# A change to a kernel

A Trainium2 kernel in raw Bass. Each change is traced through the code before it is run; then its result is given, and at the end why.

## The inputs

From the reference program:

~~~python
kernel_name = 'mk_seq_postln_d1_jaxref_r4_0025b4'
~~~

The reference program's inputs, by name, type and shape:

~~~text
L0_attn_tokens: float32 [8, 1024, 256]
L0_attn_qkv_w: float32 [768, 256]
L0_attn_qkv_b: float32 [768]
L0_attn_out_w: float32 [256, 256]
L0_attn_out_b: float32 [256]
L0_ffn_w_gate: float32 [704, 256]
L0_ffn_w_up: float32 [704, 256]
L0_ffn_w_down: float32 [256, 704]
~~~

## The kernel

This version passes the check below. Parts that the changes do not touch are left out, as marked.

~~~python
from contextlib import ExitStack
import concourse.bass as bass
from concourse import mybir
ALU = mybir.AluOpType
ACT = mybir.ActivationFunctionType
AX_X = mybir.AxisListType.X
F32 = mybir.dt.float32
F16 = mybir.dt.float16
F32R = mybir.dt.float32r
I32 = mybir.dt.int32
P = 128
FP4_BLOCK = 16
EXPONENT = 0x7F800000
SNAP = 1.5 * 2.0 ** 22
BELOW = 1.0 - 2.0 ** -24
QK_SCALE = 1024.0
LN_EPS = 1e-5
def attention_and_fp4_ffn(nc, x, xT, qkv_wT, qkv_b, out_wT, out_b, gate_up_w, down_w,
                          rope_cos, rope_sin, identity, out):
    D, TOKENS = xT.shape
    SEQ = rope_cos.shape[0]
    HD = rope_cos.shape[1]
    H = D // HD
    I = down_w.shape[1]
    DC = D // P
    IC = -(-I // P)
    HALF = I // 2
    KB = SEQ // P
    TILES = TOKENS // P
    PAIRS = H // 2
    GH = 4
    NQ = 512
    QH = SEQ // NQ
    UNITS = TILES
    assert (H // GH) * QH == KB and TOKENS // SEQ * KB == UNITS
    QN = 4 * HD
    NB_I, NB_D = I // FP4_BLOCK, D // FP4_BLOCK
    GU_TILES = 2 * I // P
    SM_SCALE = float(HD) ** -0.5 / QK_SCALE ** 2
    LAG = dict(xs=0, wg=0, wt=1, wd=GU_TILES, a1=1, a2=2, attn=KB + 2, post=KB + 3)
    LAG["c0"] = LAG["post"] + KB // QH - 1
    LAG["c1"], LAG["c2"], LAG["c3"], LAG["store"] = (LAG["c0"] + k for k in (1, 2, 2, 3))
    LAG["c3_late"], LAG["store_late"] = LAG["c3"] + 1, LAG["store"] + 1
    LATE = UNITS + LAG["attn"] - LAG["c3"]
    ITEMS = {s: (0, UNITS) for s in LAG} | dict(
        wg=(0, GU_TILES), wt=(0, GU_TILES), wd=(0, DC), c3=(0, LATE), store=(0, LATE),
        c3_late=(LATE, UNITS), store_late=(LATE, UNITS))
    assert LAG["wd"] + DC <= LAG["c1"]
    STEPS = UNITS + LAG["store_late"]
    def active(u):
        return frozenset(s for s, lag in LAG.items() if ITEMS[s][0] <= u - lag < ITEMS[s][1])
    def c3_item(u, on_):
        return u - LAG["c3"] if "c3" in on_ else u - LAG["c3_late"] if "c3_late" in on_ else None
    with ExitStack() as ctx:
        def sb(name, shape, dt=F32):
            return ctx.enter_context(nc.sbuf_tensor(name, shape, dt))
        def sem(name):
            return ctx.enter_context(nc.semaphore(name))
# ... lines 59 to 67 left out
        outb = sb("outb", [P, D])
        cosb = sb("cosb", [P, KB, HD])
        sinb = sb("sinb", [P, KB, HD])
        mhalf = sb("mhalf", [P, 1])
        ones = sb("ones", [P, 1])
        epsb = sb("epsb", [P, 1])
        xT_s = sb("xT_s", [P, DC, P])
        xT_hi, xT_lo = sb("xT_hi", [P, DC, P], F32R), sb("xT_lo", [P, DC, P], F32R)
        qk = sb("qk", [P, 2 * D])
        rot_c = sb("rot_c", [P, 2 * D])
        rot_s = sb("rot_s", [P, 2 * D])
        ssq = sb("ssq", [P, 2 * H])
        rnorm = sb("rnorm", [P, 2 * H])
        qkn = sb("qkn", [P, 2 * H, HD])
        qk16 = sb("qk16", [P, 2 * H, 4, HD], F16)
        kT = sb("kT", [P, 2 * PAIRS, SEQ], F16)
        qT = sb("qT", [P, 3 * PAIRS, NQ], F16)
        vbuf = sb("vbuf", [P, 2 * KB, D])
        vst = sb("vst", [P, KB, GH, 2 * HD])
        prob = sb("prob", [P, 2, GH, NQ])
        osb = sb("osb", [P, NQ])
        xb = sb("xb", [P, D])
        oraw = sb("oraw", [P, DC, P])
        osum = sb("osum", [P, DC, P])
        onT = sb("onT", [P, DC, P])
        x1 = sb("x1", [P, D])
        xq = sb("xq", [P, D])
        xqT_hi, xqT_lo = sb("xqT_hi", [P, DC, P], F32R), sb("xqT_lo", [P, DC, P], F32R)
        h = sb("h", [P, IC * P])
        hqT_hi, hqT_lo = sb("hqT_hi", [P, IC, P], F32R), sb("hqT_lo", [P, IC, P], F32R)
        y2 = sb("y2", [P, D])
        am = sb("am", [P, NB_I])
        sc = sb("sc", [P, NB_I])
        ri = sb("ri", [P, NB_I])
        xn = sb("xn", [P, I])
        ex = sb("ex", [P, I])
        carrier = sb("carrier", [P, 1])
        st1 = sb("st1", [P, 6])
        mv1 = sb("mv1", [P, 2])
        ve1 = sb("ve1", [P, 1])
        rs1 = sb("rs1", [P, 1])
        st2 = sb("st2", [P, 6])
        mv2 = sb("mv2", [P, 2])
        ve2 = sb("ve2", [P, 1])
        rs2 = sb("rs2", [P, 1])
        wqkv_in = prob[:].rearrange("p j h n -> p (j h n)")[:, 0:DC * 3 * D].rearrange("p (c n) -> p c n", c=DC)
        scores = ctx.enter_context(nc.psum_tensor("scores", [P, 2, 2, NQ], F32))
        pv = ctx.enter_context(nc.psum_tensor("pv", [P, NQ], F32))
        bank = [ctx.enter_context(nc.psum_tensor(f"bank{i}", [P, 512], F32)) for i in range(3)]
        BA, BC0, BC1 = bank
        oS = nc.dram_tensor("attn_outT", [TOKENS // SEQ * H * 2 * HD, SEQ], F32).ap()
        ORDER = {
            "vec_wg": [f"quant{i}" for i in range(9)],
            "vec_wd": [f"quant{i}" for i in range(9)],
            "pe_wg": ["wgu"],
            "pe_wd": ["wdna", "wdnb"],
            "act_wg": ["wgu"],
            "act_wd": ["wdna", "wdnb"],
            "pe_a1": ["qk", "v"],
            "pe_a2": ["qT", "kT"],
            "pe_sc": [f"s{j}{p}" for j in range(KB) for p in range(2)],
            "pe_pv": [f"o{j}" for j in range(KB)],
            "pe_c1": ["attn_out", "xT"],
            "pe_c2": ["g0", "u0", "g1", "u1", "hTa", "hTb"],
            "pe_c3": ["down"],
            "act_xs": ["hi"],
            "act_a1": ["square"],
            "act_a2": ["hi_q", "hi_k", "qT"],
            "act_exp": [f"e{j}{p}" for j in range(KB) for p in range(2)],
            "act_post": ["osb"],
            "act_c1": ["xqT"],
            "act_c2": ["th0", "th1", "hTa", "hTb"],
            "vec_xs": ["lo"],
            "vec_a1": ["qk", "v", "rot_s", "ssq", "clamp"],
            "vec_a2": ["norm", "kT"],
            "vec_wt": ["wgu"],
            "vec_wdt": ["wdna", "wdnb"],
            "vec_x1": ["lo"],
            "vec_h": ["lo_a", "lo_b"],
            "vec_c0": ["recip", "onT"],
            "vec_c1": ["y", "stats", "aggr", "x1"] + [f"quant{i}" for i in range(9)],
            "vec_c2": ["s0", "h0", "s1", "h1"] + [f"quant{i}" for i in range(9)],
            "vec_c3": ["y", "stats", "aggr", "out"],
            "pool_a1": ["rot_c", "rot", "rnorm"],
            "lo_a2": ["lo_q", "lo_k"],
            "pool_attn": ["v_head", "v_tail"],
            "pool_c1": ["xb", "veps", "rstd"],
            "pool_c2": ["x1res"],
            "pool_c3": ["veps", "rstd"],
        }
        S = {name: sem(name) for name in ORDER}
        def at(name, step, i):
            return len(ORDER[name]) * i + ORDER[name].index(step) + 1
        def first(i):
            return isinstance(i, int) and i == 0
        def wait(eng, name, step, i):
            if not isinstance(i, int) or i >= 0:
                eng.wait_ge(S[name], at(name, step, i))
        d_wqkv = sem("d_wqkv")
        d_const = sem("d_const")
        d_gu = sem("d_gu")
        d_down = sem("d_down")
        d_xT = sem("d_xT")
        d_x = sem("d_x")
        d_oraw = sem("d_oraw")
        d_osb = sem("d_osb")
        d_out = sem("d_out")
        su_vec, su_act, su_pool = sem("su_vec"), sem("su_act"), sem("su_pool")
        N_CONST = 6
        N_SU_POOL = 4
        N_ORAW = 2 * DC
        def k_columns(t):
            return kT[:, bass.ds(((t // KB) % 2) * PAIRS, PAIRS), bass.ds((t % KB) * P, P)]
        def q_columns(t):
            per_half = NQ // P
            return qT[:, bass.ds(((t // per_half) % 3) * PAIRS, PAIRS), bass.ds((t % per_half) * P, P)]
        def low_parts(eng, t):
            for which in range(2):
                wait(eng, "act_a2", f"hi_{'qk'[which]}", t)
                heads = slice(which * H, (which + 1) * H)
                dst = qk16[:, heads, 1::2, :] if which == 0 else qk16[:, heads, 2:4, :]
                hi = qk16[:, heads, 0::2, :] if which == 0 else qk16[:, heads, 0:2, :]
                eng.tensor_tensor(dst, qkn[:, heads, None, :].broadcast_to([P, H, 2, HD]), hi,
                                  ALU.subtract).then_inc(S["lo_a2"], 1)
        def transposed_qk(on_):
            return (BA[:] if "attn" in on_ else scores[:, 0, 0, :]).bitcast(F16)
        def squares(on_):
            return (qkn[:] if "attn" in on_ else h[:, 0:2 * D].rearrange("p (h d) -> p h d", d=HD))
        def v_bank(on_):
            return BA[:, 0:D] if "attn" in on_ else scores[:, 1, 0, 0:D]
        def tail(on_):
            return ("c2" in on_ or "c3_late" in on_) and "attn" not in on_
        def x1_copy(t, on_):
            return prob[:, 0, 3, bass.ds((t % 2) * D, D)] if tail(on_) else y2[:]
        def gate_up_banks(i, on_):
            return (scores[:, i, 0, 0:HALF], scores[:, i, 1, 0:HALF]) if tail(on_) else (BC0[:, 0:HALF], BC1[:, 0:HALF])
        def attn_out_bank(on_):
            return BA[:, 0:D] if tail(on_) else BC0[:, 0:D]
        def xT_bank(on_):
            return pv[:, 0:D] if tail(on_) else BC0[:, 0:D]
        block = ctx.enter_context(nc.Block())
        def steps(unit):
            for u in range(STEPS):
                unit(u, active(u))
        @block.sync
        def _(sp):
            sp.dma_start(wqkv_in, qkv_wT.rearrange("(c p) n -> p c n", p=P)).then_inc(d_wqkv, 16)
            for dst, src in ((ident[:], identity), (wout[:], out_wT.rearrange("(c p) n -> p c n", p=P)),
                             (qkvb[:], qkv_b.partition_broadcast(P)), (outb[:], out_b.partition_broadcast(P)),
                             (cosb[:], rope_cos.rearrange("(t p) d -> p t d", p=P)),
                             (sinb[:], rope_sin.rearrange("(t p) d -> p t d", p=P))):
                sp.dma_start(dst, src).then_inc(d_const, 16)
            def unit(u, on_):
                if "xs" in on_:
                    t = u - LAG["xs"]
                    wait(sp, "vec_xs", "lo", t - 1)
                    sp.dma_start(xT_s[:], xT[:, bass.ds(t * P, P)].rearrange("(c p) n -> p c n", p=P))\
                      .then_inc(d_xT, 16)
                for stage in ("store", "store_late"):
                    if stage in on_:
                        t = u - LAG[stage]
                        wait(sp, "vec_c3", "out", t)
                        sp.dma_start(out[bass.ds(t * P, P), :], y2[:]).then_inc(d_out, 16)
                if "wg" in on_:
                    t = u - LAG["wg"]
                    wait(sp, "vec_wg", "quant8", t - 1)
                    sp.dma_start(x1[:], gate_up_w[bass.ds(t * P, P), :]).then_inc(d_gu, 16)
                if "wd" in on_:
                    t = u - LAG["wd"]
                    wait(sp, "pe_wd", "wdnb", t - 1)
                    sp.dma_start(h[:, 0:I], down_w[bass.ds(t * P, P), :]).then_inc(d_down, 16)
                if "post" in on_:
                    a = u - LAG["post"]
                    wait(sp, "act_post", "osb", a)
                    row = ((a // KB) * (H // GH) + a % (H // GH)) * (GH * 2 * HD)
                    col = ((a // (H // GH)) % QH) * NQ
                    sp.dma_start(oS[bass.ds(row, P), bass.ds(col, NQ)], osb[:]).then_inc(d_osb, 16)
                if "c0" in on_:
                    t = u - LAG["c0"]
                    wait(sp, "vec_c0", "onT", t - 1)
                    sp.wait_ge(d_osb, (t // (KB // QH)) * (16 * (KB // QH)) + 16 * (KB // QH))
                    head = oS[:, bass.ds((t % KB) * P, P)].rearrange("(c h r) n -> c h r n", h=PAIRS, r=2 * HD)
                    for c in range(DC):
                        group = bass.ds((t // KB) * DC + c, 1)
                        sp.dma_start(oraw[:, c, :], head[group, :, 0:HD, :]).then_inc(d_oraw, 16)
                        sp.dma_start(osum[:, c, :], head[group, :, HD:2 * HD, :]).then_inc(d_oraw, 16)
                    wait(sp, "vec_c1", "y", t - 1)
                    sp.dma_start(xb[:], x[bass.ds(t * P, P), :]).then_inc(d_x, 16)
            steps(unit)
            sp.wait_ge(d_out, 16 * TILES)
            sp.wait_ge(d_osb, 16 * UNITS)
        @block.tensor
        def _(pe):
            pe.wait_ge(d_const, 16 * N_CONST)
            pe.wait_ge(su_vec, 3)
            def unit(u, on_):
                ta1, ta2 = u - LAG["a1"], u - LAG["a2"]
                a = u - LAG["attn"]
                tc1, tc2, t3 = u - LAG["c1"], u - LAG["c2"], c3_item(u, on_)
                k_pair = ((a // KB) % 2) * PAIRS + (a % (H // GH)) * 2
                q_pair = ((a // (H // GH)) % 3) * PAIRS + (a % (H // GH)) * 2
                def score(j):
                    if j == 0:
                        wait(pe, "vec_a2", "kT", (a // KB) * KB + KB - 1)
                        wait(pe, "act_a2", "qT", (a // (H // GH)) * (NQ // P) + NQ // P - 1)
                    for p in range(2):
                        wait(pe, "act_exp", f"e{(j - 1) % KB}{p}", a if j else a - 1)
                        for ab in range(2):
                            rows = slice(ab * QN, (ab + 1) * QN)
                            last = pe.matmul(scores[:, p, ab, :], kT[rows, k_pair + p, j * P:(j + 1) * P],
                                             qT[rows, q_pair + p, :], start=True, stop=True,
                                             tile_position=(ab * QN, 0))
                        last.then_inc(S["pe_sc"], 1)
                def output(j, a):
                    if j == 0:
                        wait(pe, "pool_attn", "v_head", a)
                        wait(pe, "act_post", "osb", a - 1)
                    if j == KB - 1:
                        wait(pe, "pool_attn", "v_tail", a)
                    wait(pe, "act_exp", f"e{j}1", a)
                    for hh in range(GH):
                        r = 2 * HD * hh
                        last = pe.matmul(pv[r:r + 2 * HD, :], vst[:, j, hh, :], prob[:, j % 2, hh, :],
                                         start=j == 0, stop=j == KB - 1, tile_position=(0, r))
                    last.then_inc(S["pe_pv"], 1)
                def project(out_, lhsT, rhs, s, chunks):
                    for c in range(chunks):
                        last = pe.matmul(out_, lhsT[:, c, :], rhs[:, c, :], start=c == 0, stop=c == chunks - 1)
                    last.then_inc(S[s], 1)
                def project_parts(out_, lhsT, rhs, cols, s, chunks=DC):
                    for c in range(chunks):
                        for l, w in ((0, 0), (1, 0), (0, 1)):
                            last = pe.matmul(out_, lhsT[l][:, c, :], rhs[w][:, c, cols],
                                             start=(c, l, w) == (0, 0, 0), stop=(c, l, w) == (chunks - 1, 0, 1))
                    last.then_inc(S[s], 1)
# ... lines 303 to 318 left out
                def h_transposes():
                    wait(pe, "vec_c2", "quant8", tc2)
                    wait(pe, "vec_c3", "y", tc2 - 1)
                    for c in range(4):
                        last = pe.transpose(BC1[:, c * P:(c + 1) * P], h[:, c * P:(c + 1) * P], ident[:])
                    last.then_inc(S["pe_c2"], 1)
                    if "c1" in on_ and not tail(on_):
                        wait(pe, "vec_c1", "y", tc1)
                    for c in range(4, IC):
                        last = pe.transpose(BC0[:, (c - 4) * P:(c - 3) * P], h[:, c * P:(c + 1) * P], ident[:])
                    last.then_inc(S["pe_c2"], 1)
                def qk_transposes(which):
                    if which == 0:
# ... lines 332 to 334 left out
                        if "a1" in on_ and "attn" in on_:
                            wait(pe, "vec_a1", "v", ta1)
                    else:
                        wait(pe, "act_a2", "qT", ta2)
                    flat = qk16[:].rearrange("p h f d -> p (h f d)")
                    view = transposed_qk(on_)
                    for p in range(PAIRS):
                        c = (which * PAIRS + p) * P
                        last = pe.transpose(view[:, p * P:(p + 1) * P], flat[:, c:c + P], ident16[:])
                    last.then_inc(S["pe_a2"], 1)
                def gate_up_transposed():
                    t = u - LAG["wt"]
                    wait(pe, "vec_wg", "quant8", t)
                    wait(pe, "vec_wt", "wgu", t - 1)
                    for c in range(DC):
                        last = pe.transpose(BC0[:, c * P:(c + 1) * P], xq[:, c * P:(c + 1) * P], ident[:])
                    last.then_inc(S["pe_wg"], 1)
                def down_transposed():
                    t = u - LAG["wd"]
                    wait(pe, "vec_wd", "quant8", t)
                    wait(pe, "vec_wt", "wgu", GU_TILES - 1)
                    wait(pe, "vec_wdt", "wdnb", t - 1)
                    for c in range(4):
                        last = pe.transpose(BC0[:, c * P:(c + 1) * P], h[:, c * P:(c + 1) * P], ident[:])
                    last.then_inc(S["pe_wd"], 1)
                    for c in range(4, IC):
                        last = pe.transpose(BC1[:, (c - 4) * P:(c - 3) * P], h[:, c * P:(c + 1) * P], ident[:])
                    last.then_inc(S["pe_wd"], 1)
                def aux(slot):
                    if slot == 6 and "wd" in on_:
                        down_transposed()
                    if slot in (0, 1) and "c2" in on_:
                        gate_up(slot)
                    if slot == 2 and "a1" in on_:
                        wait(pe, "vec_xs", "lo", ta1)
                        wait(pe, "vec_a1", "v", ta1 - 1)
                        if "attn" in on_:
                            wait(pe, "vec_a2", "kT", ta2 - 1)
# ... lines 373 to 375 left out
                    if slot == 3 and "a1" in on_:
                        if "attn" in on_:
                            wait(pe, "vec_a1", "qk", ta1)
                        project_parts(v_bank(on_), (xT_hi, xT_lo), (wqkv_hi, wqkv_lo), slice(2 * D, 3 * D), "pe_a1")
                    if slot == 4 and "c1" in on_:
                        if first(tc1):
                            wait(pe, "vec_wdt", "wdnb", DC - 1)
                        wait(pe, "vec_c0", "onT", tc1)
                        if tail(on_):
                            wait(pe, "vec_c1", "y", tc1 - 1)
# ... lines 386 to 417 left out
        def _(act):
            act.wait_ge(d_wqkv, 16)
            act.activation(wqkv_hi[:], wqkv_in, ACT.Copy).then_inc(su_act, 1)
            def unit(u, on_):
# ... lines 422 to 424 left out
                def exps(j):
                    if "attn" not in on_:
                        return
                    wait(act, "pe_pv", f"o{(j - 2) % KB}", a if j >= 2 else a - 1)
                    for p in range(2):
                        wait(act, "pe_sc", f"s{j}{p}", a)
                        act.activation(prob[:, j % 2, 2 * p:2 * p + 2, :], scores[:, p, :, :], ACT.Exp,
                                       scale=SM_SCALE).then_inc(S["act_exp"], 1)
                def tanh(i):
                    if "c2" in on_:
                        wait(act, "pe_c2", f"g{i}", tc2)
                        wait(act, "pe_c2", "hTb", tc2 - 1)
                        act.activation(h[:, i * HALF:(i + 1) * HALF], gate_up_banks(i, on_)[0], ACT.Tanh, scale=0.5)\
                           .then_inc(S["act_c2"], 1)
                def xq_hi():
                    if "c1" in on_:
                        wait(act, "pe_c1", "xT", tc1)
                        wait(act, "pe_c2", "u1", tc1 - 1)
                        act.activation(xqT_hi[:], xT_bank(on_).rearrange("p (c n) -> p c n", c=DC), ACT.Copy)\
                           .then_inc(S["act_c1"], 1)
                exps(0)
                tanh(0)
                if "post" in on_:
                    wait(act, "pe_pv", f"o{KB - 1}", ap)
                    if not isinstance(ap, int) or ap > 0:
                        act.wait_ge(d_osb, 16 * ap)
                    act.activation(osb[:], pv[:], ACT.Copy).then_inc(S["act_post"], 1)
                exps(1)
                tanh(1)
                if "a2" in on_:
                    wait(act, "vec_a2", "norm", ta2)
                    wait(act, "pe_a2", "kT", ta2 - 1)
                    for which in range(2):
                        heads = slice(which * H, (which + 1) * H)
                        dst = qk16[:, heads, 0::2, :] if which == 0 else qk16[:, heads, 0:2, :]
                        act.activation(dst, qkn[:, heads, None, :].broadcast_to([P, H, 2, HD]), ACT.Copy)\
                           .then_inc(S["act_a2"], 1)
                exps(2)
# ... lines 463 to 474 left out
                if "a1" in on_:
                    wait(act, "vec_a1", "qk", ta1)
                    if "attn" in on_:
                        wait(act, "lo_a2", "lo_k", ta1 - 1)
                    act.activation(squares(on_), qk[:].rearrange("p (h d) -> p h d", d=HD), ACT.Square)\
                       .then_inc(S["act_a1"], 1)
                exps(4)
                if "a2" in on_:
                    wait(act, "pe_a2", "qT", ta2)
                    if ta2 % (NQ // P) == 0:
                        wait(act, "pe_sc", f"s{KB - 1}1", (ta2 // (NQ // P) - 2) * (H // GH) - 1)
                    act.activation(q_columns(ta2), transposed_qk(on_).rearrange("p (h n) -> p h n", h=PAIRS), ACT.Copy)\
                       .then_inc(S["act_a2"], 1)
                exps(5)
# ... lines 489 to 497 left out
                exps(6)
                if "wd" in on_:
                    t = u - LAG["wd"]
                    wait(act, "pe_wd", "wdna", t)
                    act.activation(wdn_hi[:, 0:4, bass.ds(t * P, P)],
# ... lines 503 to 512 left out
        def _(dve):
            def quantize(src, n, dst, floor, chain, part, scratch=(xn, ex, am, sc, ri)):
                xn, ex, am, sc, ri = scratch
                nb = n // FP4_BLOCK
                blocks = lambda t: t.rearrange("p (b k) -> p b k", k=FP4_BLOCK)
                wide = lambda t: t[:, 0:nb, None].broadcast_to([P, nb, FP4_BLOCK])
                v, e = xn[:, 0:n], ex[:, 0:n]
                ops = [
                    lambda: dve.tensor_reduce(am[:, 0:nb], blocks(src), AX_X, ALU.max, apply_absolute_value=True),
                    lambda: dve.tensor_scalar(sc[:, 0:nb], am[:, 0:nb], 1.0 / 6.0, floor, ALU.mult, ALU.max),
                    lambda: dve.reciprocal(ri[:, 0:nb], sc[:, 0:nb]),
                    lambda: dve.tensor_tensor(blocks(v), blocks(src), wide(ri), ALU.mult),
                    lambda: dve.tensor_scalar(e.bitcast(I32), v.bitcast(I32), EXPONENT, None, ALU.bitwise_and),
                    lambda: dve.tensor_scalar(e, e, 1.0, SNAP, ALU.max, ALU.mult),
                    lambda: dve.scalar_tensor_tensor(v, v, BELOW, e, ALU.mult, ALU.add),
                    lambda: dve.tensor_tensor(v, v, e, ALU.subtract),
                    lambda: dve.tensor_tensor(blocks(dst), blocks(v), wide(sc), ALU.mult),
                ]
                for k in part:
                    chain(ops[k])
# ... lines 533 to 539 left out
            def unit(u, on_):
                ta1, ta2 = u - LAG["a1"], u - LAG["a2"]
                a = u - LAG["attn"]
                tc0, tc1, tc2, t3 = u - LAG["c0"], u - LAG["c1"], u - LAG["c2"], c3_item(u, on_)
                def chained(name, i):
                    count = [0]
                    def chain(op, alone=False):
                        k = count[0]
                        if k:
                            wait(dve, name, ORDER[name][k - 1], i)
                        if alone:
                            dve.memset(carrier[:], 0.0)
                        op().then_inc(S[name], 1)
                        count[0] += 1
                    return chain
                c1, c2, c3 = chained("vec_c1", tc1), chained("vec_c2", tc2), chained("vec_c3", t3)
                def weight_tiles():
                    if "wg" in on_:
                        t = u - LAG["wg"]
                        wg = chained("vec_wg", t)
                        dve.wait_ge(d_gu, 16 * (t + 1))
                        wait(dve, "vec_wg", "quant8", t - 1)
                        quantize(x1[:], D, xq[:], 1e-12, wg, range(8))
                        wait(dve, "pe_wg", "wgu", t - 1)
                        quantize(x1[:], D, xq[:], 1e-12, wg, (8,))
                    if "wd" in on_:
                        t = u - LAG["wd"]
                        wd = chained("vec_wd", t)
                        dve.wait_ge(d_down, 16 * (t + 1))
                        wait(dve, "vec_wg", "quant8", GU_TILES - 1)
                        wait(dve, "vec_wd", "quant8", t - 1)
                        quantize(h[:, 0:I], I, h[:, 0:I], 1e-12, wd, range(9))
                def gate_up_weights_lo():
                    if "wt" in on_:
                        t = u - LAG["wt"]
                        wait(dve, "act_wg", "wgu", t)
                        cols = bass.ds(t * P, P)
                        dve.tensor_tensor(wgu_lo[:, :, cols], BC0[:, 0:D].rearrange("p (c n) -> p c n", c=DC),
                                          wgu_hi[:, :, cols], ALU.subtract).then_inc(S["vec_wt"], 1)
                def down_weights_lo():
                    if "wd" in on_:
                        t = u - LAG["wd"]
                        cols = bass.ds(t * P, P)
                        wait(dve, "act_wd", "wdna", t)
                        dve.tensor_tensor(wdn_lo[:, 0:4, cols], BC0[:].rearrange("p (c n) -> p c n", c=4),
                                          wdn_hi[:, 0:4, cols], ALU.subtract).then_inc(S["vec_wdt"], 1)
                        wait(dve, "act_wd", "wdnb", t)
                        dve.tensor_tensor(wdn_lo[:, 4:IC, cols],
                                          BC1[:, 0:(IC - 4) * P].rearrange("p (c n) -> p c n", c=IC - 4),
                                          wdn_hi[:, 4:IC, cols], ALU.subtract).then_inc(S["vec_wdt"], 1)
                def split_x():
                    if "xs" in on_:
                        t = u - LAG["xs"]
                        wait(dve, "act_xs", "hi", t)
                        wait(dve, "pe_a1", "v", t - 1)
                        dve.tensor_tensor(xT_lo[:], xT_s[:], xT_hi[:], ALU.subtract).then_inc(S["vec_xs"], 1)
                def add_qk_bias():
                    if "a1" in on_:
                        wait(dve, "pe_a1", "qk", ta1)
                        wait(dve, "pool_a1", "rot_c", ta1 - 1)
                        wait(dve, "vec_a1", "rot_s", ta1 - 1)
                        wait(dve, "act_a1", "square", ta1 - 1)
                        dve.tensor_tensor(qk[:], BA[:, 0:2 * D], qkvb[:, 0:2 * D], ALU.add)\
                           .then_inc(S["vec_a1"], 1)
                def add_v_bias():
                    if "a1" in on_:
                        wait(dve, "pe_a1", "v", ta1)
                        if "attn" in on_:
                            wait(dve, "pool_attn", "v_tail", a)
                        dve.tensor_tensor(vbuf[:, bass.ds(ta1 % (2 * KB), 1), :], v_bank(on_)[:, None, :],
                                          qkvb[:, None, 2 * D:3 * D], ALU.add).then_inc(S["vec_a1"], 1)
                def rotate_sine():
                    if "a1" in on_:
                        wait(dve, "pool_a1", "rnorm", ta1 - 1)
                        wait(dve, "vec_a1", "qk", ta1)
                        swapped = qk[:].rearrange("p (h d e) -> p h d e", d=HD // 2, e=2)[:, :, :, ::-1]
                        table = sinb[:, bass.ds(ta1 % KB, 1), :].rearrange("p o (d e) -> p o d e", e=2)\
                            .broadcast_to([P, 2 * H, HD // 2, 2])
                        dve.tensor_tensor(rot_s[:].rearrange("p (h d e) -> p h d e", d=HD // 2, e=2), swapped,
                                          table, ALU.mult).then_inc(S["vec_a1"], 1)
                def squared_norms():
                    if "a1" in on_:
                        wait(dve, "act_a1", "square", ta1)
                        dve.tensor_reduce(ssq[:], squares(on_), AX_X, ALU.add).then_inc(S["vec_a1"], 1)
                        wait(dve, "vec_a1", "ssq", ta1)
                        dve.tensor_scalar(ssq[:], ssq[:], 1e-24, None, ALU.max).then_inc(S["vec_a1"], 1)
                def normalise():
                    if "a2" in on_:
                        wait(dve, "pool_a1", "rnorm", ta2)
                        wait(dve, "lo_a2", "lo_k", ta2 - 1)
                        dve.tensor_tensor(qkn[:], rot_c[:].rearrange("p (h d) -> p h d", d=HD),
                                          rnorm[:, :, None].broadcast_to([P, 2 * H, HD]), ALU.mult)\
                           .then_inc(S["vec_a2"], 1)
                def store_kT():
                    if "a2" in on_:
                        wait(dve, "pe_a2", "kT", ta2)
                        if "attn" in on_:
                            wait(dve, "pe_sc", f"s{KB - 1}1", a - 1)
                        dve.tensor_copy(k_columns(ta2), transposed_qk(on_).rearrange("p (h n) -> p h n", h=PAIRS))\
                           .then_inc(S["vec_a2"], 1)
                def divide():
                    if "c0" in on_:
                        dve.wait_ge(d_oraw, 16 * N_ORAW * (tc0 + 1))
                        dve.reciprocal(osum[:], osum[:]).then_inc(S["vec_c0"], 1)
                        wait(dve, "vec_c0", "recip", tc0)
                        wait(dve, "pe_c1", "attn_out", tc0 - 1)
                        dve.tensor_tensor(onT[:], oraw[:], osum[:], ALU.mult).then_inc(S["vec_c0"], 1)
                def attention_residual(*part):
                    if "c1" not in on_:
                        return
                    if 0 in part:
                        wait(dve, "pe_c1", "attn_out", tc1)
                        wait(dve, "pool_c1", "xb", tc1)
                        wait(dve, "pool_c2", "x1res", tc1 - 1)
                        if first(tc1):
                            wait(dve, "vec_wd", "quant8", DC - 1)
                            wait(dve, "pe_wg", "wgu", GU_TILES - 1)
                        c1(lambda: dve.tensor_tensor(x1[:], attn_out_bank(on_), xb[:], ALU.add))
                    if 1 in part:
                        c1(lambda: dve.bn_stats(st1[:], x1[:]))
                    if 2 in part:
                        c1(lambda: dve.bn_aggr(mv1[:], st1[:]), alone=True)
                def first_norm():
                    if "c1" in on_:
                        wait(dve, "pool_c1", "rstd", tc1)
                        c1(lambda: dve.tensor_scalar(x1[:], x1[:], mv1[:, 0:1], rs1[:], ALU.subtract, ALU.mult))
                def quantize_x1(*part, scratch=(xn, ex, am, sc, ri)):
                    if "c1" in on_:
                        if 0 in part:
                            wait(dve, "pe_c1", "xT", tc1 - 1)
                            if tail(on_):
                                wait(dve, "pe_pv", f"o{KB - 1}", UNITS - 1)
                            elif "c2" in on_:
                                wait(dve, "vec_c2", "quant8", tc2)
                        quantize(x1[:], D, xq[:], 1e-12, c1, part, scratch)
                def xqT_parts():
                    if "c1" in on_:
                        wait(dve, "act_c1", "xqT", tc1)
                        wait(dve, "pe_c2", "u1", tc1 - 1)
                        dve.tensor_tensor(xqT_lo[:], xT_bank(on_).rearrange("p (c n) -> p c n", c=DC), xqT_hi[:],
                                          ALU.subtract).then_inc(S["vec_x1"], 1)
                def gated(i):
                    if "c2" not in on_:
                        return
                    if i == 0:
                        if first(tc2):
                            wait(dve, "pe_wd", "wdnb", DC - 1)
                        wait(dve, "vec_c1", "quant8", tc2)
                    cols = slice(i * HALF, (i + 1) * HALF)
                    gate, up = gate_up_banks(i, on_)
                    wait(dve, "act_c2", f"th{i}", tc2)
                    c2(lambda: dve.scalar_tensor_tensor(h[:, cols], h[:, cols], 1.0, gate, ALU.add, ALU.mult))
                    wait(dve, "pe_c2", f"u{i}", tc2)
                    c2(lambda: dve.tensor_tensor(h[:, cols], h[:, cols], up, ALU.mult))
                def quantize_h(*part):
                    if "c2" in on_:
                        quantize(h[:, 0:I], I, h[:, 0:I], 2e-12, c2, part)
                def hqT_parts():
                    if "c2" in on_:
                        wait(dve, "act_c2", "hTa", tc2)
                        dve.tensor_tensor(hqT_lo[:, 0:4, :], BC1[:].rearrange("p (c n) -> p c n", c=4),
                                          hqT_hi[:, 0:4, :], ALU.subtract).then_inc(S["vec_h"], 1)
                        wait(dve, "act_c2", "hTb", tc2)
                        dve.tensor_tensor(hqT_lo[:, 4:IC, :],
                                          BC0[:, 0:(IC - 4) * P].rearrange("p (c n) -> p c n", c=IC - 4),
                                          hqT_hi[:, 4:IC, :], ALU.subtract).then_inc(S["vec_h"], 1)
                def ffn_residual(*part):
                    if t3 is None:
                        return
                    if 0 in part:
                        wait(dve, "pe_c3", "down", t3)
# ... lines 711 to 715 left out
                    if 1 in part:
                        c3(lambda: dve.bn_stats(st2[:], y2[:]))
                    if 2 in part:
                        c3(lambda: dve.bn_aggr(mv2[:], st2[:]), alone=True)
                def second_norm():
                    if t3 is not None:
                        wait(dve, "pool_c3", "rstd", t3)
                        c3(lambda: dve.tensor_scalar(y2[:], y2[:], mv2[:, 0:1], rs2[:], ALU.subtract, ALU.mult))
                if tail(on_):
                    own = [prob[:, 0, k, 0:D] for k in range(2)] + [prob[:, 1, k, 0:NB_D] for k in range(3)]
                    gated(0)
                    gated(1)
                    for k in range(3):
                        quantize_h(k)
                        attention_residual(k)
                    quantize_h(3)
                    ffn_residual(0)
                    first_norm()
                    ffn_residual(1)
                    quantize_x1(0, scratch=own)
                    ffn_residual(2)
                    for k in range(1, 9):
                        quantize_x1(k, scratch=own)
                        if k >= 4:
                            quantize_h(k)
# ... lines 741 to 747 left out
                    add_v_bias()
                    rotate_sine()
                    if "a2" in on_:
                        low_parts(dve, ta2)
                    split_x()
                    squared_norms()
                    gate_up_weights_lo()
                    weight_tiles()
                    store_kT()
                else:
                    if "c2" not in on_:
                        normalise()
                    weight_tiles()
                    gate_up_weights_lo()
                    gated(0)
                    if "c2" in on_:
                        normalise()
                    gated(1)
                    quantize_h(0, 1, 2, 3)
                    add_qk_bias()
                    quantize_h(4, 5, 6)
                    add_v_bias()
                    quantize_h(7, 8)
                    rotate_sine()
                    split_x()
# ... lines 773 to 786 left out
        def _(pool):
            pool.memset(vst[:], 1.0).then_inc(su_pool, 1)
            pool.memset(mhalf[:], -0.5).then_inc(su_pool, 1)
            pool.memset(ones[:], 1.0).then_inc(su_pool, 1)
            pool.memset(epsb[:], LN_EPS).then_inc(su_pool, 1)
            pool.wait_ge(su_pool, N_SU_POOL)
            pool.wait_ge(d_const, 16 * N_CONST)
            def unit(u, on_):
                ta1, ta2 = u - LAG["a1"], u - LAG["a2"]
                a = u - LAG["attn"]
                tc1, tc2, t3 = u - LAG["c1"], u - LAG["c2"], c3_item(u, on_)
                if "attn" in on_:
                    wait(pool, "vec_a1", "v", (a // KB) * KB + KB - 1)
                    wait(pool, "pe_pv", f"o{KB - 2}", a - 1)
                    pool.tensor_copy(vst[:, 0:KB - 1, :, 0:HD], v_blocks(a, 0, KB - 1)).then_inc(S["pool_attn"], 1)
                if "c2" in on_:
# ... lines 803 to 806 left out
                    elif not isinstance(tc2, int) or tc2 > 0:
                        pool.wait_ge(d_out, 16 * tc2)
                    pool.tensor_tensor(x1_copy(tc2, on_), x1[:], ones[:].broadcast_to([P, D]), ALU.mult)\
                        .then_inc(S["pool_c2"], 1)
                if "attn" in on_:
# ... lines 812 to 818 left out
                if "a1" in on_:
                    wait(pool, "vec_a1", "qk", ta1)
                    wait(pool, "vec_a2", "norm", ta1 - 1)
                    table = cosb[:, bass.ds(ta1 % KB, 1), :].broadcast_to([P, 2 * H, HD])
                    view = rot_c[:].rearrange("p (h d) -> p h d", d=HD)
                    pool.tensor_tensor(view, qk[:].rearrange("p (h d) -> p h d", d=HD), table, ALU.mult)\
                        .then_inc(S["pool_a1"], 1)
                    wait(pool, "pool_a1", "rot_c", ta1)
                    wait(pool, "vec_a1", "rot_s", ta1)
                    pool.tensor_tensor(rot_c[:], rot_c[:], rot_s[:], ALU.add).then_inc(S["pool_a1"], 1)
                if "c1" in on_:
                    wait(pool, "vec_c1", "aggr", tc1)
                    pool.tensor_tensor(ve1[:], mv1[:, 1:2], epsb[:], ALU.add).then_inc(S["pool_c1"], 1)
                    wait(pool, "pool_c1", "veps", tc1)
                    pool.tensor_tensor(rs1[:], ve1[:], mhalf[:, 0:1], ALU.pow).then_inc(S["pool_c1"], 1)
                if "a1" in on_:
                    wait(pool, "vec_a1", "clamp", ta1)
                    pool.tensor_tensor(rnorm[:], ssq[:], mhalf[:].broadcast_to([P, 2 * H]), ALU.pow)\
                        .then_inc(S["pool_a1"], 1)
                if t3 is not None:
                    wait(pool, "vec_c3", "aggr", t3)
                    pool.tensor_tensor(ve2[:], mv2[:, 1:2], epsb[:], ALU.add).then_inc(S["pool_c3"], 1)
                    wait(pool, "pool_c3", "veps", t3)
                    pool.tensor_tensor(rs2[:], ve2[:], mhalf[:, 0:1], ALU.pow).then_inc(S["pool_c3"], 1)
            def v_blocks(a, first, n):
                return vbuf[:, bass.ds(((a // KB) % 2) * KB + first, n),
                            bass.ds((a % (H // GH)) * (GH * HD), GH * HD)]\
                    .rearrange("p k (h d) -> p k h d", d=HD)
            steps(unit)
def kernel(L0_attn_tokens, L0_attn_qkv_w, L0_attn_qkv_b, L0_attn_out_w, L0_attn_out_b,
# ... lines 849 to 852 left out
    B, SEQ, D = L0_attn_tokens.shape
    HD = 16
    inv_freq = (np.float32(1.0) / np.float32(2500) ** (np.arange(HD // 2, dtype=np.float32) / np.float32(HD // 2)))
    theta = (np.arange(SEQ, dtype=np.float32)[:, None] * inv_freq.astype(np.float32)[None, :]).astype(np.float32)
    cos = np.repeat(np.cos(theta.astype(np.float64)), 2, axis=1) * QK_SCALE
    sin = np.stack([-np.sin(theta.astype(np.float64)), np.sin(theta.astype(np.float64))], axis=-1).reshape(SEQ, HD)
    sin = sin * QK_SCALE
    arrays = {
        "x": np.ascontiguousarray(L0_attn_tokens).reshape(B * SEQ, D),
        "xT": np.ascontiguousarray(np.asarray(L0_attn_tokens).reshape(B * SEQ, D).T),
        "qkv_wT": np.ascontiguousarray(np.asarray(L0_attn_qkv_w).T),
        "qkv_b": np.asarray(L0_attn_qkv_b),
# ... lines 865 to 873 left out
    args = [nc.dram_tensor(f"in_{n}", a.shape, mybir.dt.from_np(a.dtype), kind="ExternalInput").ap()
            for n, a in arrays.items()]
    res = nc.dram_tensor("out", (B * SEQ, D), F32, kind="ExternalOutput").ap()
    attention_and_fp4_ffn(nc, *args, res)
    got = run_bass_kernel_spmd(nc, [{f"in_{n}": a for n, a in arrays.items()}], core_ids=[0])
    return got.results[0]["out"].reshape(B, SEQ, D)
~~~

## The check

Each version is built for the chip and then run in the instruction-level simulator with its race detector on. The run must end, and the outputs must be finite and agree with the reference within bounds. A version can fail by a data race, a semaphore race, a deadlock, NaN or inf, wrong values, a read of memory that it has not written, or a refusal by the build. The simulator fills memory that was never written with NaN and refuses most reads of bytes that still belong to an earlier tile. The race detector takes semaphore waits and drains, with what follows from them, as order. Queue order serves between TensorE's matmuls and transposes, except in the row-tile case below; on another engine it does not order a compute instruction's write after an earlier compute instruction's read, whatever the distance. It also counts as data races, when nothing orders them, two engines on one PSUM bank and 32-partition quadrant, reads included; two matmuls from different row tiles of one tiling mode into one bank and quadrant; and two Pool instructions in which different Q7 cores both read or both write the same 16 partitions, the cores being counted from each operand's start partition. A wait on an engine's compute instruction covers its earlier compute instructions. Most reads of SBUF or PSUM bytes last written under another tensor's name are refused, padding included.

## Change 1, to the kernel above

~~~diff
--- before.py
+++ after.py
@@ -38,7 +38,8 @@
     GU_TILES = 2 * I // P
     SM_SCALE = float(HD) ** -0.5 / QK_SCALE ** 2
     LAG = dict(xs=0, wg=0, wt=1, wd=GU_TILES, a1=1, a2=2, attn=KB + 2, post=KB + 3)
-    LAG["c0"] = LAG["post"] + KB // QH - 1
+    LAG["sums"] = LAG["post"] + 1
+    LAG["c0"] = LAG["post"] + KB // QH + 1
     LAG["c1"], LAG["c2"], LAG["c3"], LAG["store"] = (LAG["c0"] + k for k in (1, 2, 2, 3))
     LAG["c3_late"], LAG["store_late"] = LAG["c3"] + 1, LAG["store"] + 1
     LATE = UNITS + LAG["attn"] - LAG["c3"]
@@ -77,6 +78,7 @@
         rot_c = sb("rot_c", [P, 2 * D])
         rot_s = sb("rot_s", [P, 2 * D])
         ssq = sb("ssq", [P, 2 * H])
+        ssqc = sb("ssqc", [P, 2 * H])
         rnorm = sb("rnorm", [P, 2 * H])
         qkn = sb("qkn", [P, 2 * H, HD])
         qk16 = sb("qk16", [P, 2 * H, 4, HD], F16)
@@ -89,6 +91,7 @@
         xb = sb("xb", [P, D])
         oraw = sb("oraw", [P, DC, P])
         osum = sb("osum", [P, DC, P])
+        sums = sb("sums", [P, 2, GH * NQ // P])
         onT = sb("onT", [P, DC, P])
         x1 = sb("x1", [P, D])
         xq = sb("xq", [P, D])
@@ -115,6 +118,7 @@
         pv = ctx.enter_context(nc.psum_tensor("pv", [P, NQ], F32))
         bank = [ctx.enter_context(nc.psum_tensor(f"bank{i}", [P, 512], F32)) for i in range(3)]
         BA, BC0, BC1 = bank
+        rS = nc.dram_tensor("inverse_sums", [TOKENS // SEQ * H, SEQ], F32).ap()
         oS = nc.dram_tensor("attn_outT", [TOKENS // SEQ * H * 2 * HD, SEQ], F32).ap()
         ORDER = {
             "vec_wg": [f"quant{i}" for i in range(9)],
@@ -138,17 +142,18 @@
             "act_c1": ["xqT"],
             "act_c2": ["th0", "th1", "hTa", "hTb"],
             "vec_xs": ["lo"],
-            "vec_a1": ["qk", "v", "rot_s", "ssq", "clamp"],
+            "vec_a1": ["qk", "v", "rot_s", "ssq"],
             "vec_a2": ["norm", "kT"],
             "vec_wt": ["wgu"],
             "vec_wdt": ["wdna", "wdnb"],
             "vec_x1": ["lo"],
             "vec_h": ["lo_a", "lo_b"],
-            "vec_c0": ["recip", "onT"],
+            "vec_sums": ["recip"],
+            "vec_c0": ["onT"],
             "vec_c1": ["y", "stats", "aggr", "x1"] + [f"quant{i}" for i in range(9)],
             "vec_c2": ["s0", "h0", "s1", "h1"] + [f"quant{i}" for i in range(9)],
             "vec_c3": ["y", "stats", "aggr", "out"],
-            "pool_a1": ["rot_c", "rot", "rnorm"],
+            "pool_a1": ["rot_c", "rot", "clamp", "rnorm"],
             "lo_a2": ["lo_q", "lo_k"],
             "pool_attn": ["v_head", "v_tail"],
             "pool_c1": ["xb", "veps", "rstd"],
@@ -171,6 +176,7 @@
         d_x = sem("d_x")
         d_oraw = sem("d_oraw")
         d_osb = sem("d_osb")
+        d_sums, d_rsum = sem("d_sums"), sem("d_rsum")
         d_out = sem("d_out")
         su_vec, su_act, su_pool = sem("su_vec"), sem("su_act"), sem("su_pool")
         N_CONST = 6
@@ -195,6 +201,12 @@
             return (qkn[:] if "attn" in on_ else h[:, 0:2 * D].rearrange("p (h d) -> p h d", d=HD))
         def v_bank(on_):
             return BA[:, 0:D] if "attn" in on_ else scores[:, 1, 0, 0:D]
+        def sums_rows(dram, a, rows_a_head, row):
+            head = ((a // KB) * H + (a % (H // GH)) * GH)
+            col = ((a // (H // GH)) % QH) * NQ
+            first = head * rows_a_head + row
+            return dram[first:first + (GH - 1) * rows_a_head + 1:rows_a_head, col:col + NQ]\
+                .rearrange("h (i n) -> h i n", n=GH * NQ // P)
         def tail(on_):
             return ("c2" in on_ or "c3_late" in on_) and "attn" not in on_
         def x1_copy(t, on_):
@@ -242,15 +254,27 @@
                     row = ((a // KB) * (H // GH) + a % (H // GH)) * (GH * 2 * HD)
                     col = ((a // (H // GH)) % QH) * NQ
                     sp.dma_start(oS[bass.ds(row, P), bass.ds(col, NQ)], osb[:]).then_inc(d_osb, 16)
+                if "sums" in on_:
+                    a = u - LAG["sums"]
+                    wait(sp, "vec_sums", "recip", a)
+                    sp.dma_start(sums_rows(rS, a, 1, 0), sums[:, a % 2, :]).then_inc(d_rsum, 16)
+                if "post" in on_:
+                    a = u - LAG["post"]
+                    sp.wait_ge(d_osb, 16 * (a + 1))
+                    if a >= 2:
+                        sp.wait_ge(d_rsum, 16 * (a - 1))
+                    sp.dma_start(sums[:, a % 2, :], sums_rows(oS, a, 2 * HD, HD)).then_inc(d_sums, 16)
                 if "c0" in on_:
                     t = u - LAG["c0"]
                     wait(sp, "vec_c0", "onT", t - 1)
-                    sp.wait_ge(d_osb, (t // (KB // QH)) * (16 * (KB // QH)) + 16 * (KB // QH))
+                    sp.wait_ge(d_rsum, 16 * (KB // QH) * (t // (KB // QH) + 1))
                     head = oS[:, bass.ds((t % KB) * P, P)].rearrange("(c h r) n -> c h r n", h=PAIRS, r=2 * HD)
                     for c in range(DC):
                         group = bass.ds((t // KB) * DC + c, 1)
                         sp.dma_start(oraw[:, c, :], head[group, :, 0:HD, :]).then_inc(d_oraw, 16)
-                        sp.dma_start(osum[:, c, :], head[group, :, HD:2 * HD, :]).then_inc(d_oraw, 16)
+                        rows = rS[(t // KB) * H + c * PAIRS:(t // KB) * H + (c + 1) * PAIRS, None,
+                                  (t % KB) * P:(t % KB + 1) * P]
+                        sp.dma_start(osum[:, c, :], rows.broadcast_to([PAIRS, HD, P])).then_inc(d_oraw, 16)
                     wait(sp, "vec_c1", "y", t - 1)
                     sp.dma_start(xb[:], x[bass.ds(t * P, P), :]).then_inc(d_x, 16)
             steps(unit)
@@ -568,7 +592,7 @@
                         dve.wait_ge(d_down, 16 * (t + 1))
                         wait(dve, "vec_wg", "quant8", GU_TILES - 1)
                         wait(dve, "vec_wd", "quant8", t - 1)
-                        quantize(h[:, 0:I], I, h[:, 0:I], 1e-12, wd, range(9))
+                        quantize(h[:, 0:I], I, h[:, 0:I], 1e-12, wd, range(8))
                 def gate_up_weights_lo():
                     if "wt" in on_:
                         t = u - LAG["wt"]
@@ -621,8 +645,6 @@
                     if "a1" in on_:
                         wait(dve, "act_a1", "square", ta1)
                         dve.tensor_reduce(ssq[:], squares(on_), AX_X, ALU.add).then_inc(S["vec_a1"], 1)
-                        wait(dve, "vec_a1", "ssq", ta1)
-                        dve.tensor_scalar(ssq[:], ssq[:], 1e-24, None, ALU.max).then_inc(S["vec_a1"], 1)
                 def normalise():
                     if "a2" in on_:
                         wait(dve, "pool_a1", "rnorm", ta2)
@@ -637,11 +659,14 @@
                             wait(dve, "pe_sc", f"s{KB - 1}1", a - 1)
                         dve.tensor_copy(k_columns(ta2), transposed_qk(on_).rearrange("p (h n) -> p h n", h=PAIRS))\
                            .then_inc(S["vec_a2"], 1)
+                def invert_sums():
+                    if "sums" in on_:
+                        a = u - LAG["sums"]
+                        dve.wait_ge(d_sums, 16 * (a + 1))
+                        dve.reciprocal(sums[:, a % 2, :], sums[:, a % 2, :]).then_inc(S["vec_sums"], 1)
                 def divide():
                     if "c0" in on_:
                         dve.wait_ge(d_oraw, 16 * N_ORAW * (tc0 + 1))
-                        dve.reciprocal(osum[:], osum[:]).then_inc(S["vec_c0"], 1)
-                        wait(dve, "vec_c0", "recip", tc0)
                         wait(dve, "pe_c1", "attn_out", tc0 - 1)
                         dve.tensor_tensor(onT[:], oraw[:], osum[:], ALU.mult).then_inc(S["vec_c0"], 1)
                 def attention_residual(*part):
@@ -725,6 +750,7 @@
                     own = [prob[:, 0, k, 0:D] for k in range(2)] + [prob[:, 1, k, 0:NB_D] for k in range(3)]
                     gated(0)
                     gated(1)
+                    invert_sums()
                     for k in range(3):
                         quantize_h(k)
                         attention_residual(k)
@@ -757,6 +783,7 @@
                 else:
                     if "c2" not in on_:
                         normalise()
+                    invert_sums()
                     weight_tiles()
                     gate_up_weights_lo()
                     gated(0)
@@ -832,8 +859,10 @@
                     wait(pool, "pool_c1", "veps", tc1)
                     pool.tensor_tensor(rs1[:], ve1[:], mhalf[:, 0:1], ALU.pow).then_inc(S["pool_c1"], 1)
                 if "a1" in on_:
-                    wait(pool, "vec_a1", "clamp", ta1)
-                    pool.tensor_tensor(rnorm[:], ssq[:], mhalf[:].broadcast_to([P, 2 * H]), ALU.pow)\
+                    wait(pool, "vec_a1", "ssq", ta1)
+                    pool.tensor_scalar(ssqc[:], ssq[:], 1e-24, None, ALU.max).then_inc(S["pool_a1"], 1)
+                    wait(pool, "pool_a1", "clamp", ta1)
+                    pool.tensor_tensor(rnorm[:], ssqc[:], mhalf[:].broadcast_to([P, 2 * H]), ALU.pow)\
                         .then_inc(S["pool_a1"], 1)
                 if t3 is not None:
                     wait(pool, "vec_c3", "aggr", t3)
~~~

### Trace

1. The diff, in order.
   - LAG: adds `sums` = post+1, and `c0` moves from post+KB//QH-1 to post+KB//QH+1; c1, c2, c3 and store follow.
   - New SBUF: `ssqc` [P, 2H] and `sums` [P, 2, GH*NQ//P = 16].
   - New DRAM: `rS`.
   - ORDER: `vec_a1` loses "clamp", `vec_sums` is new, `vec_c0` loses "recip", `pool_a1` gains "clamp". `vec_wd` is not edited.
   - New semaphores `d_sums`, `d_rsum`; new helper `sums_rows`.
   - SP: a store of `sums` to `rS`, a load of `sums` from `oS`, the c0 wait now on `d_rsum`, and `osum` loaded from `rS` by broadcast.
   - Vector: the `wd` quantize goes from `range(9)` to `range(8)`; the clamp leaves `squared_norms`; `invert_sums` is added in two branches; the reciprocal leaves `divide`.
   - Pool: the clamp writes `ssqc`, and `rnorm` reads it.

2. LAG. The assert is `LAG["wd"] + DC <= LAG["c1"]`; c1 grows by 2, so it still holds. `active` and `ITEMS` are built from LAG, and `sums` gets (0, UNITS).

3. Does the sums load match in shape? `sums_rows` gives [4, NQ] rearranged to [4, 32, 16] against `sums[:, a % 2, :]` of [128, 16]: 2048 elements on each side. The unchanged `oraw[:, c, :]` load is likewise [128, 128] from a four-dimensional source, so differing ranks are an accepted form. For `oS` the row is head*32+16, stepping 32 for four heads: the first row of each sums half, which `vst`'s ones columns produce. For `rS` the step is 1. The last index is first+(GH-1)*rows_a_head, inside the tensor.

4. Is `oS` written before the sums load? The load follows `sp.wait_ge(d_osb, 16 * (a + 1))`, and a+1 osb stores have been issued by then, so the full count covers them all. The Trainium skill's DMA page says the full completion increment is what orders DMAs, and this wait uses it.

5. Slots of `sums`. Load a=0 writes slot 0 at u=post. At u=post+1 the Vector engine waits `d_sums` 16, inverts, and SP waits "recip" 0 = 1 before storing slot 0 to `rS`. At a=2, slot 0 is reloaded after `d_rsum` reaches 16*(2-1)=16. By then stores 0 and 1 have both been issued, since the "sums" block comes before this "post" block in SP's unit. Can the count of 16 be met by a mix of the two? The same DMA page says two DMAs in flight sharing one semaphore can satisfy a count before the earlier one has landed. Nothing printed waits for store 0 before store 1 is issued, so this is a real candidate for a semaphore race, first met at u=post+2 = KB+5.

6. The c0 wait `16 * (KB // QH) * (t // (KB // QH) + 1)`: for t=0 it needs KB//QH stores, and by u=c0, KB//QH+1 have been issued. This has the same shape of concern as step 5, and is met later.

7. The moved clamp. `pool_a1` now has four entries: rot_c, rot, clamp, rnorm. Pool issues rot_c, rot, then clamp and rnorm, in that order, four increments per trip. `wait(pool, "vec_a1", "ssq", ta1)` orders the read of `ssq`, and the "clamp" wait orders `ssqc` before `rnorm`. The Vector engine emits qk, v, rot_s, ssq: four per trip, as ORDER lists. Next trip's write of `ssq` comes after `rotate_sine`, which waits "rnorm" of ta1-1, so the write follows the Pool read. Closed by that wait. Pool operands are all SBUF.

8. `divide`: one increment, `vec_c0` has one entry, and `at("onT", i)` = i+1. Consistent. `osum` is only read there, and SP's reload waits "onT" t-1.

9. The `wd` quantize. `"vec_wd": [f"quant{i}" for i in range(9)]` keeps length 9, so `wait(..., "vec_wd", "quant8", t)` asks for 9t+9. `quantize` runs `for k in part: chain(ops[k])`, and `chain` does `op().then_inc(S[name], 1)` once per op. With `range(8)` one trip gives 8 increments. Is quant8 issued elsewhere for `wd`, as `weight_tiles` does for `wg` with a separate `(8,)` call? The `wg` block has `quantize(..., wg, range(8))` and then `quantize(..., wg, (8,))`. The `wd` block ends after the single call, and its chain is local to it. No second call exists.

10. Run by hand.
   - t=0, u=GU_TILES: the Vector engine waits `d_down` 16, then `wait(dve, "vec_wd", "quant8", -1)` is skipped. Ops 0..7 raise `vec_wd` to 8; inner waits reach at most quant6 = 7.
   - PE at slot 6 calls `down_transposed`, whose `wait(pe, "vec_wd", "quant8", 0)` needs 9. The value is 8.
   - t=1, next unit: before it adds anything, the Vector engine executes `wait(dve, "vec_wd", "quant8", 0)`, needing 9 from its own earlier work. It holds at 8.
   - If DC were 1 there would be no t=1, and PE would still need 9 with no further increment.
   PE never increments `pe_wd`, and the Vector engine's `vec_wd` is incremented only in this block. SP's t=1 `wait(sp, "pe_wd", "wdnb", 0)` also holds. No later instruction on any of these queues can be reached.

11. Does anything printed avoid this? The call `if slot == 6 and "wd" in on_: down_transposed()` is printed; `aux`, `qk_transposes` and `unit` are partly left out, but an unseen line could hardly add to `vec_wd`, since `chained("vec_wd", t)` is the visible producer. A build-time objection to the new operands was tested in step 3 and not found.

12. Order against steps 5 and 6. SP holds at u=GU_TILES+1 in its "wd" block, and the "post" block of the same unit comes after it. The `d_rsum` question starts only at u=KB+5. With the old assert GU_TILES + DC <= KB+3+KB//QH, the two are close in unit number, but the missing ninth increment stops the run on every schedule. The lost multiply by `sc` would also spoil `h`, yet no output is reached. The forecast is that PE and the Vector engine both stand for ever on `vec_wd` 9 with the value at 8: a deadlock.

Verdict before the run: it deadlocks (chance of passing: 2 in 100).

### Result

The version deadlocked.

~~~text
DeadlockException: Deadlock detected!
simulate(): machine quiescent with 11 timeline(s) still parked — deadlock:
  Core 0: PE waits for DVE, DVE waits for PE.
  Core 0: PE is stuck at I-1854 (EventSemaphore, just before kernel.py:382): vec_wd (Sem101) is 8 and must be >= 9. DVE I-18648 (TensorReduce, kernel.py:545) would add 1, but comes 8 instructions after I-18634, where DVE is stuck; 7 more instructions would add to it.
  Core 0: DVE is stuck at I-18634 (EventSemaphore, just before kernel.py:660): pe_a2 (Sem107) is 19 and must be >= 20. PE I-1869 (Matmult, kernel.py:367) would add 1, but comes 14 instructions after I-1854, where PE is stuck; 108 more instructions would add to it.
  Core 0: ACT is stuck at I-13961 (Activation, kernel.py:526): pe_wd (Sem103) is 0 and must be >= 1. PE I-1858 (Matmult, kernel.py:382) would add 1, but comes 4 instructions after I-1854, where PE is stuck; 3 more instructions would add to it.
  Core 0: PL is stuck at I-25412 (TensorCopy, kernel.py:828): pe_pv (Sem109) is 13 and must be >= 15. PE 
~~~

## Trying a fix

Steps 9 and 10 found it: `vec_wd` is 8, PE needs 9, and DVE waits in `store_kT` for `pe_a2` 20. `range(9)` must supply the ninth increment and product. Step 5's uncounted store is also real: `d_rsum` must cover earlier stores before the next.

~~~diff
--- before.py
+++ after.py
@@ -258,4 +258,6 @@
                     a = u - LAG["sums"]
                     wait(sp, "vec_sums", "recip", a)
+                    if a:
+                        sp.wait_ge(d_rsum, 16 * a)
                     sp.dma_start(sums_rows(rS, a, 1, 0), sums[:, a % 2, :]).then_inc(d_rsum, 16)
                 if "post" in on_:
@@ -593,5 +595,5 @@
                         wait(dve, "vec_wg", "quant8", GU_TILES - 1)
                         wait(dve, "vec_wd", "quant8", t - 1)
-                        quantize(h[:, 0:I], I, h[:, 0:I], 1e-12, wd, range(8))
+                        quantize(h[:, 0:I], I, h[:, 0:I], 1e-12, wd, range(9))
                 def gate_up_weights_lo():
                     if "wt" in on_:
~~~

Nine increments a trip let PE transpose `h` and then release `store_kT`. Store `a` to `rS` is now issued after `d_rsum` reaches 16 * a, so the counts that "post" and "c0" wait for are complete before the one uncounted store starts. The added wait names only stores already issued, so it cannot close a cycle. The remaining risk is the later pipeline, especially the shifted tail, whose left-out waits were never reached. Chance of passing: 88 in 100.

The patched version passed the check.

The run confirms both edits together, not the `if a:` wait alone; the patched version was not run on a chip. The patch cures the deadlock and closes the shared count of `d_rsum`, giving up the overlap of successive stores to `rS`. Waiting for 16 * a in "post" would also serve. "The one uncounted store" is false for "c0": up to KB//QH may be uncounted, all issued after the counted ones landed.

## Why change 1 failed

A wait counts entries of `ORDER`, so every entry needs an increment on every trip. The rule comes from the code: `at` multiplies by the length of the list, and `chain` adds one per op. Before the change `range(9)` matched the nine names.

`d_rsum` has a second rule: an uncounted increment is safe only after the wait or after the increments counted. The Trainium skill's DMA page gives the reason: the engines of two DMAs in flight can fill one count together. No run isolated this. A chip would hang on the missing increment too (not run): nothing else in the printed code raises `vec_wd`.

The trace in hindsight. The forecast of a deadlock was right. Steps 9 and 10 decided it: nine names, eight increments, PE waiting for 9 at 8.

Step 10 is false in "t=1, next unit: before it adds anything, the Vector engine executes" that wait: DVE never got there; it stopped in unit 11 on `pe_a2`, 19 against 20. Step 12 repeats it with "PE and the Vector engine both stand for ever on `vec_wd` 9"; only PE does.

Step 11's "could hardly add" rested on left-out lines; the message settles it at 8.

The shared `d_rsum` of steps 5 and 6 was never run by itself: the failing run did not reach u = 13, and the patched version already waits for the earlier stores. By the order of the code step 5's concern holds, since store a - 1 is issued with no wait for store a - 2.

To carry over. When a change shortens a list of chained operations, count the increments per trip against the names in `ORDER` and every wait on the last name, in all engines that wait on it.
